# A change to a kernel

A Trainium2 kernel in raw Bass. Each change is traced through the code before it is run; then its result is given, and at the end why.

## The inputs

From the reference program:

~~~python
kernel_name = 'mk_prb_d2_jaxref_r8_92b0a2'
~~~

The reference program's inputs, by name, type and shape:

~~~text
L0_attn_x: float32 [1, 2048, 128]
L0_attn_norm_weight: float32 [128]
L0_attn_Wk: float32 [64, 128]
L0_attn_Wv: float32 [128, 128]
L0_attn_Wq: float32 [64, 128]
L0_attn_eta: float32 [64]
L0_attn_Wout: float32 [128, 128]
L0_ffn_w_gate: float32 [128, 16]
L0_ffn_w_noise: float32 [128, 16]
L0_ffn_W1: float32 [16, 128, 256]
L0_ffn_b1: float32 [16, 256]
L0_ffn_W2: float32 [16, 256, 128]
L0_ffn_b2: float32 [16, 128]
L1_attn_wq: float32 [1, 128, 128]
L1_attn_wk: float32 [1, 128, 128]
L1_attn_wv: float32 [1, 128, 128]
L1_attn_wo: float32 [128, 128]
L1_ffn_w1_w: float32 [512, 128]
L1_ffn_w1_s: float32 [512]
L1_ffn_w2_w: float32 [512, 128]
L1_ffn_w2_s: float32 [512]
L1_ffn_h1_w: float32 [512, 512]
L1_ffn_h1_s: float32 [512]
L1_ffn_h2_w: float32 [512, 512]
L1_ffn_h2_s: float32 [512]
L1_ffn_w3_w: float32 [128, 512]
L1_ffn_w3_s: float32 [128]
~~~

## The kernel

This version passes the check below. Parts that the changes do not touch are left out, as marked.

~~~python
from contextlib import ExitStack
import numpy as np
import concourse.bass as bass
from concourse import mybir
ALU = mybir.AluOpType
ACT = mybir.ActivationFunctionType
AX = mybir.AxisListType
F32 = mybir.dt.float32
I32 = mybir.dt.int32
F16, BF16 = mybir.dt.float16, mybir.dt.bfloat16
P = 128
T, D = 2048, 128
NT = T // P
F = 64
HALF = 16
S = T // HALF
L = 2 * HALF
W = S
# ... lines 19 to 21 left out
BANK = 512
# ... lines 23 to 32 left out
C_ID, C_CAUSAL, C_ONES, C_END = 0, 128, 256, 384
PAD = 32
RW = PAD + L + 4
R_G, R_T, R_X, R_Q, R_SQ, R_CD, R_D, R_C, R_R, R_B, R_S, R_P, R_E = 0, 1, 2, 4, 5, 6, 7, 9, 10, 12, 13, 16, 17
STEP = 3
SCAN = R_E + 1
FAR = 13
FAR_BANK = 4
# ... lines 41 to 48 stand in the diff
def shape_constants():
    c = np.zeros((P, C_END), np.float32)
    i = np.arange(P)
    c[:, C_ID:C_ID + P] = np.eye(P)
    c[:, C_CAUSAL:C_CAUSAL + P] = np.where(i[None, :] > i[:, None], -1e30, 0.0)
    c[:, C_ONES:C_ONES + P] = 1.0
    return c
# ... lines 56 to 58 left out
    def did(self, instruction):
        instruction.then_inc(self.semaphore, 1)
        self.n += 1
        return self.n
    def need(self, n):
        self.engine.wait_ge(self.semaphore, n + self.offset)
def program(nc, a, out):
    with ExitStack() as ctx:
        def sb(name, shape, dt=F32):
            return ctx.enter_context(nc.sbuf_tensor(name, shape, dt))
        def sem(name):
            return ctx.enter_context(nc.semaphore(name))
        x = sb("x", [P, NT, D])
        xn = sb("xn", [P, NT, D])
        xT = sb("xT", [P, T])
        con = sb("con", [P, C_END])
        ident = con[:, C_ID:C_ID + P]
        ones = con[:, C_ONES:C_ONES + P]
# ... lines 77 to 83 left out
        w2e = sb("w2e", [P, 2, D])
        b1e = sb("b1e", [P, 2])
        b2e = sb("b2e", [1, D])
        st = sb("st", [P, NT, 6])
        mv = sb("mv", [P, NT, 2])
        lnt = sb("lnt", [P, 7, NT])
# ... lines 90 to 93 left out
        arena = sb("arena", [P, 45000])
# ... lines 95 to 103 left out
        HT = take(2 * T).rearrange("p (h t) -> p h t", h=2)
# ... lines 105 to 114 left out
        QT, QE = take(T // 2), take(T // 2)
# ... lines 116 to 118 left out
        CC = take(3 * (L + 1) * L).rearrange("p (q j t) -> p q j t", q=3, j=L + 1)
        g_at = at[0]
        Crf = take(L * 4 * L)
# ... lines 122 to 125 left out
        Y = Yf.rearrange("p (l t) -> p l t", l=L)
        STf = take(SCAN * RW)
        ST = STf.rearrange("p (r t) -> p r t", t=RW)
        lane = take(10 * L).rearrange("p (r t) -> p r t", t=L)
        VB, MM, KD, FD, M2, MR, MZ, WJ, T0, T1 = range(10)
        VS = take(2 * L).rearrange("p (r t) -> p r t", r=2)
        VJ, SB = VS[:, 0, :], VS[:, 1, :]
        SG = take(L * SCAN).rearrange("p (j k) -> p j k", k=SCAN)
        HS = take(L + 1)
        AL = take(L)
# ... lines 136 to 149 left out
        OJF = [take((L - 1 - j) * HALF).rearrange("p (l t) -> p l t", t=HALF) for j in range(FAR, HALF)]
        GA, GY = (take(FAR * HALF).rearrange("p (l t) -> p l t", t=HALF) for _ in range(2))
# ... lines 152 to 196 left out
        mxs, nbs, rsum, rinv = (lnt[:, i, :] for i in range(2, 6))
        PS = ctx.enter_context(nc.psum_tensor("PS", [P, 8, BANK], F32))
        flag = sb("flag", [1, 1], I32)
        fits_flag = sb("fits_flag", [1, 1], I32)
        x_in = [sem(f"x_in{c}") for c in range(4)]
        early_in, eta_in, moe_in, late_in = sem("early_in"), sem("eta_in"), sem("moe_in"), sem("late_in")
        dve_order, act_order, pool_order, loop_order = (
            sem(n) for n in ("dve_order", "act_order", "pool_order", "loop_order"))
        var_ready, sd_ready = sem("var_ready"), sem("sd_ready")
        xr_ready, xn_ready, set_once, warm_set = sem("xr_ready"), sem("xn_ready"), sem("set_once"), sem("warm_set")
        xrt_done, xrt_act, xrt_dve = sem("xrt_done"), sem("xrt_act"), sem("xrt_dve")
        k_done, v_done, kphi_act, vx_ready = sem("k_done"), sem("v_done"), sem("kphi_act"), sem("vx_ready")
        vt_act, vt_dve = sem("vt_act"), sem("vt_dve")
        eta_set, k_ready, ku_ready, ku_act = sem("eta_set"), sem("k_ready"), sem("ku_ready"), sem("ku_act")
        vgram_done, vgram_act, gram_done, gram_act, gram_dve, lanes_done, lanes_act = (
            sem(n) for n in ("vgram_done", "vgram_act", "gram_done", "gram_act", "gram_dve", "lanes_done", "lanes_act"))
# ... lines 213 to 221 stand in the diff
        ao_done, x1_ready = sem("ao_done"), sem("x1_ready")
        token_ready, state_ready, pred_done, d2_ready, ss_done, s_ready = (
            sem(n) for n in ("token_ready", "state_ready", "pred_done", "d2_ready", "ss_done", "s_ready"))
        rows_ready, sum_done, sq_rows_ready, sq_done, var_s_ready, sd_s_ready = (
            sem(n) for n in ("rows_ready", "sum_done", "sq_rows_ready", "sq_done", "var_s_ready", "sd_s_ready"))
        gmt_done, gmt_act, gmw_done, gmw_act = (sem(n) for n in ("gmt_done", "gmt_act", "gmw_done", "gmw_act"))
        tab_in, small_in, h_in = sem("tab_in"), sem("small_in"), [sem(f"h_in{i}") for i in range(2)]
        var2_ready, sd2_ready, shift_ready, xn2_act, xn2_dve, xt2_done, xt2_act = (
            sem(n) for n in ("var2_ready", "sd2_ready", "shift_ready", "xn2_act", "xn2_dve", "xt2_done", "xt2_act"))
        wvo_done, wvo_act, turn_done, skip_done, skip_act, rope_dve, turned_dve, turned_pool = (
            sem(n) for n in ("wvo_done", "wvo_act", "turn_done", "skip_done", "skip_act", "rope_dve", "turned_dve", "turned_pool"))
        v1_done, v1_act = sem("v1_done"), sem("v1_act")
        s_done, bias_ready, p_ready, pt_done, pt_act, pv_done, pv_read = (
            sem(n) for n in ("s_done", "bias_ready", "p_ready", "pt_done", "pt_act", "pv_done", "pv_read"))
        z_done, tanh_ready, hA_ready = sem("z_done"), sem("tanh_ready"), sem("hA_ready")
        g1_done, g1_act, g2_done, g2_act, y_done, out_ready = (
            sem(n) for n in ("g1_done", "g1_act", "g2_done", "g2_act", "y_done", "out_ready"))
        scales_ready, mask_act = sem("scales_ready"), sem("mask_act")
        w16_ready, xh_act, xl_ready, gate_high, gate_low, wsq_act, wc_ready, tern_ready, rest_ready, low_ready = (
            sem(n) for n in ("w16_ready", "xh_act", "xl_ready", "gate_high", "gate_low", "wsq_act", "wc_ready", "tern_ready", "rest_ready", "low_ready"))
        sums_ready, sums_done, reach_ready, fits_ready, fits_done, fits_set = (sem(n) for n in ("sums_ready", "sums_done", "reach_ready", "fits_ready", "fits_done", "fits_set"))
        gw_in, gz_done, gt_ready, ga_ready, gh_done, gb_ready, gy_done, gy_read, net_order = (
            sem(n) for n in ("gw_in", "gz_done", "gt_ready", "ga_ready", "gh_done", "gb_ready", "gy_done", "gy_read", "net_order"))
        out_sem = sem("out_sem")
# ... lines 246 to 250 left out
        FULL = 3 * NT // 4
        SCORE_BANK = [gi % (3 if t < FULL else 4) for t in range(NT) for gi, _, _ in groups_of(t)]
# ... lines 253 to 273 left out
        BEHIND_AT = {4: (0,), 5: (1,), 6: (2,), 8: (3,), 9: (4,), 10: (5,)}
# ... lines 275 to 283 left out
        def _(sp):
# ... lines 285 to 290 left out
            sp.dma_start(w2e[:], a["L0_ffn_W2"][EXPERT].rearrange("(k p) o -> p k o", p=P)).then_inc(moe_in, 16)
            sp.dma_start(b1e[:], a["b1_by_partition"][EXPERT]).then_inc(moe_in, 16)
            sp.dma_start(b2e[:], a["L0_ffn_b2"][EXPERT:EXPERT + 1, :]).then_inc(moe_in, 16)
# ... lines 294 to 298 left out
            sp.dma_start(s3, a["L1_ffn_w3_s"].rearrange("(o d) -> o d", o=1).broadcast_to([P, D])).then_inc(small_in, 16)
# ... lines 300 to 302 left out
            sp.wait_ge(x1_ready, 4)
            sp.dma_start(h1S, a["h1_T"]).then_inc(h_in[0], 16)
            sp.wait_ge(turned_dve, 4)
            sp.wait_ge(turned_pool, 4)
            sp.dma_start(h2S, a["h2_T"]).then_inc(h_in[1], 16)
            for c in range(4):
# ... lines 309 to 314 stand in the diff
            with engine.If(agreed == 0):
                run()
        def network_general_path(engine, run):
            engine.wait_ge(fits_set, 1)
            fit = engine.value_load(fits_flag[0:1, 0:1], min_val=0, max_val=1)
            with engine.If(fit == 0):
                run()
        @block.tensor
        def _(pe):
            mm, tr = nc.tensor.matmul, nc.tensor.transpose
            def keep_warm(n, b):
                for _ in range(n):
                    mm(PS[:, b, :], warm[:, 0:P], warm[:, :], start=True, stop=True)
            pe.wait_ge(warm_set, 1)
            keep_warm(9, 7)
            pe.wait_ge(x_in[1], 16)
            keep_warm(4, 7)
            pe.wait_ge(var_ready, 1)
            keep_warm(3, 7)
            pe.wait_ge(early_in, 16 * 4)
            def turned_in(h):
                for n in range(8 * h, 8 * h + 8):
                    pe.wait_ge(xr_ready, n + 1)
                    i = tr(PS[:, n // 4, (n % 4) * P:(n % 4 + 1) * P], XR[:, n, :], ident)
# ... lines 339 to 402 left out
            i.then_inc(q_done, 1)
            pe.wait_ge(xn_ready, NT)
            for n in range(NT):
# ... lines 406 to 408 left out
                if n % 4 == 3:
                    i.then_inc(xnt_done, 1)
# ... lines 411 to 414 left out
            mm(PS[0:L, 7, F + 2 * D:F + 2 * D + 1], lane[:, MM, :], con[:, C_ID + LAST:C_ID + LAST + 1], start=True, stop=True).then_inc(last_done, 1)
            keep_warm(8, 6)
            pe.wait_ge(moe_in, 64)
            for h in range(2):
                for ch in range(4):
                    if h == 0:
                        pe.wait_ge(xnt_act, ch + 1)
                    if (h, ch) == (0, 0):
                        pe.wait_ge(qphi_act, 2)
# ... lines 424 to 426 left out
            def behind(k):
                sh = con[:, C_ID + 1:C_ID + 1 + P]
                b = BEHIND_BANK[k]
                if k == 0:
                    pe.wait_ge(tables_ready, 1)
                if k == 2:
                    pe.wait_ge(sb_ready, 1)
                if k == 3:
                    pe.wait_ge(near_ready, 1)
                if k >= 3:
                    pe.wait_ge(behind_act, (1, 2, 6)[k - 3])
# ... lines 438 to 440 left out
                elif k == 2:
                    n = HALF * HALF
                    mm(PS[:, b, 0:n], sh, CC[:, 0, 1:HALF + 1, 0:HALF], start=True, stop=True)
                    mm(PS[:, b, n:n + HALF], sh, ST[:, R_G, PAD:PAD + HALF], start=True, stop=True)
                    mm(PS[:, b, n + HALF:n + 4 * HALF], sh, ST[:, R_CD:R_B + 1:STEP, PAD:PAD + HALF], start=True, stop=True)
                    i = mm(PS[:, b, n + 4 * HALF:n + 6 * HALF], sh, VS[:, :, 0:HALF], start=True, stop=True)
                else:
                    n0 = BANK * (k - 3)
# ... lines 449 to 472 stand in the diff
                        h0 = F * (c % 2)
                        i = mm(PS[:, c, k * P:(k + 1) * P], QT[h0:h0 + F, (4 * two + k) * P:(4 * two + k + 1) * P], MW[h0:h0 + F, :], start=False, stop=(k == 3))
                        if k == 3:
                            i.then_inc(ao_done, 1)
# ... lines 477 to 487 stand in the diff
            mm(PS[0:L, 5, 0:1], SG[:, :, 1], con[:, C_ID + LAST:C_ID + LAST + 1], start=True, stop=True).then_inc(gcol_done, 1)
            keep_warm(1, 4)
            pe.wait_ge(rh_ready, 1)
            mm(PS[:, 6, HALF:HALF + 1], con[:, C_ID + LAST:C_ID + LAST + 1].broadcast_to([P, P]), rh[:, 1:2], start=True, stop=True).then_inc(rhb_done, 1)
            pe.wait_ge(c0_ready, 1)
            mm(PS[0:W - 1, 5, HALF:2 * HALF], con[0:W, C_ID + 1:C_ID + W], c0, start=True, stop=True).then_inc(shift_done, 1)
# ... lines 494 to 497 left out
            keep_warm(1, 4)
            pe.wait_ge(agree_ready, 1)
            mm(PS[0:1, 5, 1:2], agree[0:W - 1, :], con[0:W - 1, C_ONES:C_ONES + 1], start=True, stop=True).then_inc(count_done, 1)
            def general():
# ... lines 502 to 511 left out
                    mm(PS[:, 7, 1:2], ones[0:F, :], r2, start=True, stop=True).then_inc(sq_done, 1)
                pe.wait_ge(state_ready, T + 1)
                tr(PS[:, 4, 0:F], MS, con[0:F, C_ID:C_ID + F]).then_inc(gmt_done, 1)
                pe.wait_ge(gmt_act, 1)
                mm(PS[0:F, 7, 0:D], MT, woutT[:, :], start=True, stop=True).then_inc(gmw_done, 1)
                pe.wait_ge(gmw_act, 2)
                for c in range(4):
# ... lines 519 to 524 stand in the diff
                memory_output(two, 0, 4)
            keep_warm(4, 4)
            general_path(pe, general)
            keep_warm(2, 4)
            def normed(c):
                b = 4 * ((c + 1) % 2)
                pe.wait_ge(xn2_act, 2 * c + 2)
# ... lines 532 to 534 left out
                for n in range(4 * c, 4 * c + 4):
                    i = tr(PS[:, b, (n % 4) * P:(n % 4 + 1) * P], xn[:, n, :], ident)
# ... lines 537 to 686 left out
        def _(act):
            f = nc.scalar.activation
            o = Order(act, act_order)
            act.dma_start(con[:], a["shape_constants"]).then_inc(early_in, 16)
            act.dma_start(wkT[:], a["WkT"]).then_inc(early_in, 16)
            act.dma_start(wvT[:], a["WvT"]).then_inc(early_in, 16)
            def deviations_in(h):
                act.wait_ge(var_ready, h + 1)
                f(lnt[:, 0:2, 8 * h:8 * h + 8], lnt[:, 0:2, 8 * h:8 * h + 8], ACT.Sqrt).then_inc(sd_ready, 1)
            def values_out(ch):
                act.wait_ge(v_done, ch + 1)
                f(VT[:, ch * BANK:(ch + 1) * BANK], bank(ch), ACT.Copy).then_inc(vt_act, 1)
            def values_gram(r):
                b, s0, cnt = V_RUNS[r]
                act.wait_ge(vgram_done, r + 1)
                f(G[2 * L:3 * L, :, s0:s0 + cnt].rearrange("p j s -> p s j"), PS[0:L, b, 0:cnt * (HALF + 1)].rearrange("p (s j) -> p s j", s=cnt),
                  ACT.Copy).then_inc(vgram_act, 1)
            deviations_in(0)
            act.wait_ge(early_in, 16 * 4)
            for b in range(2):
                act.wait_ge(xrt_done, b + 1)
                f(xrT[:, b * BANK:(b + 1) * BANK], bank(b), ACT.Copy, scale=normw[:, 0:1]).then_inc(xrt_act, 1)
# ... lines 709 to 712 left out
            def keys(g):
# ... lines 714 to 716 left out
                f(e, e, ACT.Exp, scale=-1.0).then_inc(kphi_act, 1)
            def scaled_keys(g):
# ... lines 719 to 722 left out
                f(KU[:, c0:c1, 1, 0:HALF], KU[:, c0:c1, 0, 0:HALF], ACT.Copy, scale=etac[:, 0:1]).then_inc(ku_act, 1)
                f(KU[:, c0:c1 - 1, 1, HALF:L], KU[:, c0 + 1:c1, 0, 0:HALF], ACT.Copy, scale=etac[:, 0:1]).then_inc(ku_act, 1)
            def next_keys(h, g):
                c = K2 * (g + h)
                h0, h1 = slice(F * h, F * h + F), slice(F * (1 - h), F * (1 - h) + F)
                f(KU[h0, K2 * (g + 1) - 1, 0, HALF:L], KU[h1, c, 0, 0:HALF], ACT.Copy).then_inc(ku_act, 1)
                f(KU[h0, K2 * (g + 1) - 1, 1, HALF:L], KU[h1, c, 0, 0:HALF], ACT.Copy, scale=etac[h1, 0:1]).then_inc(ku_act, 1)
# ... lines 730 to 736 left out
            f(xrT[:, 2 * BANK:3 * BANK], bank(2), ACT.Copy, scale=normw[:, 0:1]).then_inc(xrt_act, 1)
# ... lines 738 to 750 left out
            for b, (r0, cnt) in enumerate(LANE_RUNS):
                act.wait_ge(lanes_done, b + 1)
                f(CC[:, 0:3, r0:r0 + cnt, :], PS[0:W, b, 0:cnt * 3 * L].rearrange("p (j q t) -> p q j t", q=3, t=L), ACT.Copy).then_inc(lanes_act, 1)
            zq = PS[:, 4:6, :].rearrange("p b c -> p (b c)")
            act.wait_ge(q_done, 1)
            f(QT, zq, ACT.Relu).then_inc(qphi_act, 1)
            n = o.did(f(QE, zq, ACT.Relu, scale=-1.0))
            o.need(n)
            f(QE, QE, ACT.Exp, scale=-1.0).then_inc(qphi_act, 1)
            def surprise(j):
                return SG[:, j, 1:SCAN:STEP]
            act.wait_ge(set_once, SET)
            act.wait_ge(lanes_act, 1)
            f(surprise(0), CC[:, 2, 1, 0:1].broadcast_to([W, SCAN // STEP]), ACT.Sqrt).then_inc(g_ready, 1)
            for ch in range(4):
                act.wait_ge(xnt_done, ch + 1)
                f(xT[:, ch * BANK:(ch + 1) * BANK], bank(ch), ACT.Copy).then_inc(xnt_act, 1)
            act.wait_ge(last_done, 2)
            f(U_LAST, PS[0:L, 7, 0:F], ACT.Copy).then_inc(last_act, 1)
            f(VW, PS[0:L, 7, F:F + D], ACT.Copy).then_inc(last_act, 1)
            f(WSUM, PS[0:L, 7, F + D:F + 2 * D], ACT.Copy).then_inc(last_act, 1)
            f(negm, PS[0:L, 7, F + 2 * D:F + 2 * D + 1], ACT.Copy, scale=-1.0).then_inc(last_act, 1)
# ... lines 773 to 778 stand in the diff
            def behind(k):
                act.wait_ge(behind_done, k + 1)
                b = BEHIND_BANK[k]
                if k < 2:
                    j0, j1 = ((0, 10), (10, HALF))[k]
                    f(Cr[:, HALF + j0:HALF + j1, 1:4, HALF:L], PS[:, b, 0:(j1 - j0) * 3 * HALF].rearrange("p (j r c) -> p j r c", r=3, c=HALF), ACT.Copy).then_inc(behind_act, 1)
                elif k == 2:
                    n = HALF * HALF
                    f(CC[:, 0, HALF + 1:L + 1, HALF:L], PS[:, b, 0:n].rearrange("p (j t) -> p j t", t=HALF), ACT.Copy).then_inc(behind_act, 1)
                    f(ST[:, R_G, PAD + HALF:PAD + L], PS[:, b, n:n + HALF], ACT.Copy).then_inc(behind_act, 1)
                    f(ST[:, R_CD:R_B + 1:STEP, PAD + HALF:PAD + L], PS[:, b, n + HALF:n + 4 * HALF].rearrange("p (r t) -> p r t", r=3), ACT.Copy).then_inc(behind_act, 1)
                    f(VS[:, :, HALF:L], PS[:, b, n + 4 * HALF:n + 6 * HALF].rearrange("p (r t) -> p r t", r=2), ACT.Copy).then_inc(behind_act, 1)
                else:
                    n0 = BANK * (k - 3)
                    n1 = min(n0 + BANK, NEAR)
                    f(OJN[1][:, n0:n1], PS[:, b, 0:n1 - n0], ACT.Copy).then_inc(behind_act, 1)
            for j in range(L):
                def of_scan(r):
                    c = PAD + j + 1 + 2 * (r - R_P)
                    return ST[:, R_P, c:c + 1]
                act.wait_ge(scan_ready, j + 1)
                f(HS[:, j + 1:j + 2], of_scan(R_E), ACT.Sqrt).then_inc(h_ready, 1)
                if j < L - 1:
                    f(ST[:, R_E, PAD + j + 1:PAD + j + 2], of_scan(R_E), ACT.Copy, scale=EPS_LN)
                    act.wait_ge(alpha_ready, j + 1)
                    act.wait_ge(h_ready, j + 1)
                    f(surprise(j + 1), HS[:, j + 1:j + 2].broadcast_to([W, SCAN // STEP]), ACT.Sqrt,
                      scale=of_scan(R_D), bias=AL[:, j:j + 1]).then_inc(g_ready, 1)
# ... lines 807 to 820 stand in the diff
            f(rhb, PS[:, 6, HALF:HALF + 1], ACT.Copy).then_inc(rhb_act, 1)
            act.wait_ge(mw_done, 1)
            act.wait_ge(rhb_act, 1)
            for h0 in (0, F):
                f(MW[h0:h0 + F, :], PS[0:F, 7, 0:D], ACT.Copy, scale=rhb[0:F, :]).then_inc(mw_act, 1)
            def general():
                with act.Fori(0, T) as t:
# ... lines 828 to 832 left out
                f(MT, PS[:, 4, 0:F], ACT.Copy).then_inc(gmt_act, 1)
                act.wait_ge(gmw_done, 1)
                for h0 in (0, F):
                    f(MW[h0:h0 + F, :], PS[0:F, 7, 0:D], ACT.Copy).then_inc(gmw_act, 1)
                act.wait_ge(ao_done, 8)
            general_path(act, general)
            def first_block(b):
                act.wait_ge(ao_done, b + 1)
                f(x[:, 4 * b:4 * b + 4, :].rearrange("p n d -> p (n d)"), bank(b), ACT.Copy).then_inc(x1_ready, 1)
            def deviations(c):
                piece = slice(4 * c, 4 * c + 4)
                act.wait_ge(var2_ready, c + 1)
                f(lnt[:, 1, piece], lnt[:, 0, piece], ACT.Sqrt).then_inc(sd2_ready, 1)
            def normed(c):
                act.wait_ge(x1_ready, max(c + 1, 2))
                act.wait_ge(shift_ready, c + 1)
                for n in range(4 * c, 4 * c + 2):
                    f(xn[:, n, :], x[:, n, :], ACT.Identity, scale=lnt[:, 1, n:n + 1], bias=lnt[:, 6, n:n + 1]).then_inc(xn2_act, 1)
            def transposed(c):
                act.wait_ge(xt2_done, c + 1)
                f(xT[:, c * BANK:(c + 1) * BANK], bank(4 * ((c + 1) % 2)), ACT.Copy).then_inc(xt2_act, 1)
            def high(c):
                f(xH[:, c * BANK:(c + 1) * BANK], xT[:, c * BANK:(c + 1) * BANK], ACT.Copy).then_inc(xh_act, 1)
# ... lines 856 to 871 left out
            for c in range(4):
# ... lines 873 to 875 left out
                f(qT1[0:ROT, cols], PS[0:ROT, b + 1, :], ACT.Copy).then_inc(skip_act, 1)
                f(kT1[0:ROT, cols], PS[ROT:P, b + 1, :], ACT.Copy).then_inc(skip_act, 1)
                if c == 0:
                    transposed(3)
                if c == 2:
                    act.wait_ge(xt2_act, 1)
                    high(0)
                    f(ident_b, ident, ACT.Copy).then_inc(mask_act, 1)
                    f(causal_b, con[:, C_CAUSAL:C_CAUSAL + P], ACT.Copy).then_inc(mask_act, 1)
            act.wait_ge(v1_act, 2)
            for c in range(2, 4):
                act.wait_ge(v1_done, c + 1)
                f(V1[:, 4 * c:4 * c + 4, :].rearrange("p n d -> p (n d)"), bank((4, 0, 5, 1)[c]), ACT.Copy).then_inc(v1_act, 1)
# ... lines 889 to 891 left out
            def tanh(u):
# ... lines 893 to 897 left out
                f(TH[u % 3], PS[:, GATE_BANK[u], 0:ZC], ACT.Tanh, scale=s1h[:, u % HT4:u % HT4 + 1]).then_inc(tanh_ready, 1)
            def weights(i):
# ... lines 900 to 908 left out
                f(WC[i % NWC], w, ACT.Square).then_inc(wsq_act, 1)
                if i >= 2:
# ... lines 911 to 913 left out
                    f(wH, w, ACT.Copy).then_inc(w16_ready, 1)
                    f(wL, w, ACT.Copy, scale=1.0 / LOW).then_inc(w16_ready, 1)
            def turned_back(t):
                for gi, c, cnt in groups_of(t):
                    act.wait_ge(pt_done, gi + 1)
                    f(PT[t % 2][:, c * P:(c + cnt) * P], PS[:, 4 + gi % 2, 0:cnt * P], ACT.Copy).then_inc(pt_act, 1)
                    yield
            for t in range(NT + 1):
# ... lines 922 to 926 left out
                if t < NT:
# ... lines 928 to 930 left out
                    for k, (gi, c, cnt) in enumerate(groups_of(t)):
                        if k >= 1:
                            next(copies, None)
                        f(Pr[t % 2][:, c * P:(c + cnt) * P], PS[:, SCORE_BANK[gi], 0:cnt * P], ACT.Exp,
                          scale=1.0 / D, bias=nbs[:, t:t + 1], accum_out=rsums[:, gi:gi + 1]).then_inc(p_ready, 1)
                for _ in copies:
                    pass
                for u in GATE_EARLY[t]:
                    if u < ACT_HIGH:
                        act.wait_ge(hA_ready, u + 1)
                        f(hAH[:, u % HT4, u // HT4 * ZC:(u // HT4 + 1) * ZC], ZA[u % NZ], ACT.Copy).then_inc(gate_high, 1)
# ... lines 942 to 945 left out
            for layer, (s_, done, read) in enumerate(((sh1, g1_done, g1_act), (sh2, g2_done, g2_act))):
# ... lines 947 to 949 left out
                for u in range(4 * HT4):
# ... lines 951 to 955 left out
                    f(FP[u % 4], bank(u % 8), ACT.Gelu, scale=s_[:, u % HT4:u % HT4 + 1])
                    f(high, bank(u % 8), ACT.Gelu, scale=s_[:, u % HT4:u % HT4 + 1]).then_inc(read, 1)
            def network():
                with act.Fori(0, 4) as c:
                    for m in range(HT4):
                        act.wait_ge(gz_done, c * HT4 + m + 1)
                        f(gT[:, m, :], bank(m), ACT.Tanh, scale=s1h[:, m:m + 1]).then_inc(gt_ready, 1)
                    for i, (b0, dst, s_) in enumerate(((0, gB, sh1), (4, gC, sh2))):
                        for m in range(HT4):
                            act.wait_ge(gh_done, c * 2 * HT4 + i * HT4 + m + 1)
                            f(dst[:, m, :], bank(b0 + m), ACT.Gelu, scale=s_[:, m:m + 1]).then_inc(gb_ready, 1)
            network_general_path(act, network)
        @block.gpsimd
        def _(pool):
            tt = nc.gpsimd.tensor_tensor
# ... lines 971 to 975 left out
            nc.gpsimd.memset(SG, 0.0).then_inc(set_once, 1)
            nc.gpsimd.memset(STf, 0.0).then_inc(set_once, 1)
            nc.gpsimd.memset(Crf, 0.0).then_inc(set_once, 1)
            nc.gpsimd.memset(Yf, 0.0).then_inc(set_once, 1)
            pool.wait_ge(set_once, 11)
            nc.gpsimd.memset(SG[:, :, 2:SCAN:STEP], 1.0).then_inc(set_once, 1)
            nc.gpsimd.memset(SG[:, :, 3:R_E:12], 1.0).then_inc(set_once, 1)
            nc.gpsimd.memset(ST[:, R_E, PAD:PAD + 1], EPS_LN).then_inc(set_once, 1)
# ... lines 984 to 995 stand in the diff
            o.need(o.did(nc.gpsimd.memset(low_scale, LOW)))
            pool.wait_ge(small_in, 16 * 13)
            pool.wait_ge(x1_ready, 4)
            for wH, wL, w in ((w1H, w1L, w1T), (w2H, w2L, w2T)):
                nc.gpsimd.tensor_copy(wH, w).then_inc(w16_ready, 1)
                nc.gpsimd.tensor_scalar(wL, w, 1.0 / LOW, None, ALU.mult).then_inc(w16_ready, 1)
            pool.wait_ge(w16_ready, 4)
            for c in range(4):
                cols = slice(c * BANK, (c + 1) * BANK)
                pool.wait_ge(rope_dve, 2 * c + 2)
                tt(kT1[ROT:P, cols], TURN[c % 2][ROT:P, 0, :], TURN[c % 2][ROT:P, 1, :], ALU.add).then_inc(turned_pool, 1)
            for c in range(4):
                cols = slice(c * BANK, (c + 1) * BANK)
# ... lines 1009 to 1011 left out
            def gate_parts(u):
                m, c = u % HT4, u // HT4
                cols = slice(c * ZC, (c + 1) * ZC)
# ... lines 1015 to 1018 left out
            def weights(i):
                pool.wait_ge(wsq_act, i + 1)
                o.need(o.did(tt(WC[i % NWC], WC[i % NWC], weights_of(i), ALU.mult)))
                tt(WC[i % NWC], WC[i % NWC], weights_of(i), ALU.subtract).then_inc(wc_ready, 1)
            for t in range(NT):
# ... lines 1024 to 1037 left out
        def _(dve):
# ... lines 1039 to 1041 left out
            R = [lane[:, i, :] for i in range(10)]
# ... lines 1043 to 1048 left out
            def variances_in(h):
# ... lines 1050 to 1054 left out
                v.tensor_scalar(lnt[:, 1, 8 * h:8 * h + 8], mv[:, 8 * h:8 * h + 8, 1], 1.0 + EPS_RMS, EPS_RMS * EPS_LN, ALU.mult, ALU.add).then_inc(var_ready, 1)
            def rms_normed(h):
# ... lines 1057 to 1059 left out
                for n in range(8 * h, 8 * h + 8):
                    v.tensor_scalar(XR[:, n, :], x[:, n, :], mv[:, n, 0:1], lnt[:, 1, n:n + 1], ALU.subtract, ALU.mult).then_inc(xr_ready, 1)
# ... lines 1062 to 1082 left out
            def keys(g):
# ... lines 1084 to 1086 left out
                v.scalar_tensor_tensor(out=KU[:, c0:c1, 0, 0:HALF], in0=z, scalar=0.0, in1=KE[:, c0 * HALF:c1 * HALF].rearrange("p (c i) -> p c i", i=HALF),
                                       op0=ALU.max, op1=ALU.add).then_inc(k_ready, 1)
# ... lines 1089 to 1094 left out
                for h in range(2):
                    h0 = slice(F * h, F * h + F)
# ... lines 1097 to 1101 left out
            for n in range(NT):
                v.tensor_scalar(xn[:, n, :], x[:, n, :], mv[:, n, 0:1], lnt[:, 0, n:n + 1], ALU.subtract, ALU.mult).then_inc(xn_ready, 1)
# ... lines 1104 to 1106 left out
                for h in range(2):
                    i = v.tensor_copy(*gram_lanes(r, h))
                i.then_inc(gram_dve, 1)
            aT, bT, V = (CC[:, q, 1:HALF + 1, :] for q in range(3))
            KAP, FUS, Dv = (CC[:, q, 0, :] for q in range(3))
            SQUARE = [W, HALF, L]
            def outer(dst, rows, columns):
# ... lines 1114 to 1121 stand in the diff
            did(v.tensor_tensor(R[FD], FUS, Dv, ALU.mult))
            did(v.tensor_tensor(R[KD], KAP, Dv, ALU.mult))
            did(v.tensor_scalar(R[WJ], Dv, float(1.0 / np.sqrt(D)), None, ALU.mult))
            last()
            v.tensor_scalar(R[MM], R[FD], 1.0 / N, None, ALU.mult).then_inc(mrow_ready, 1)
            did(v.tensor_scalar(R[MZ], R[FD], float(np.sqrt(D)) / N, None, ALU.mult))
            did(v.tensor_scalar(R[M2], R[FD], 2.0 / N, None, ALU.mult))
            did(v.tensor_scalar(R[MR], R[FD], -2.0 / N / N, None, ALU.mult))
            did(outer(O1, Dv, R[VB]))
            need(o.n - 1)
            did(outer(O2, R[M2], R[KD]))
            did(outer(O3, R[MR], R[FD]))
            did(outer(O4, R[MZ], KAP))
# ... lines 1135 to 1137 left out
            ab = did(v.tensor_tensor(TA, aT, V, ALU.mult))
            vc = did(v.scalar_tensor_tensor(out=VC, in0=V, scalar=2.0, in1=O1, op0=ALU.mult, op1=ALU.subtract))
            bv = did(v.tensor_tensor(TB, bT, V, ALU.mult))
            aw = did(v.tensor_tensor(TC, aT, R[WJ][:, 0:HALF].unsqueeze(2).broadcast_to(SQUARE), ALU.mult))
            did(v.tensor_copy(VJ[:, 0:HALF], diagonal(2)))
            need(vc)
            half = did(v.tensor_scalar(vc_diagonal, vc_diagonal, 0.5, None, ALU.mult))
            square = did(v.tensor_tensor(R[T1][:, 0:HALF], diagonal(0, 1), diagonal(0, 1), ALU.mult))
            did(v.scalar_tensor_tensor(out=Cr[:, 0:HALF, 1, 0:L - 1], in0=TA[:, :, 1:L], scalar=-2.0, in1=O2[:, :, 1:L], op0=ALU.mult, op1=ALU.add))
            need(bv)
            c1_ = did(v.scalar_tensor_tensor(out=Cr[:, 0:HALF, 3, :], in0=TB, scalar=2.0 / N, in1=O3, op0=ALU.mult, op1=ALU.add))
# ... lines 1149 to 1164 stand in the diff
                i = v.tensor_tensor(near(0, j), VC[:, j, j:HALF - 1].unsqueeze(2).broadcast_to(sh), aT[:, j, j + 2:HALF].unsqueeze(1).broadcast_to(sh), ALU.mult)
                (i.then_inc(near_ready, 1) if j == HALF - 3 else did(i))
            def far_shape(j):
                return [W, L - 1 - j, HALF]
            def far_factors(j):
# ... lines 1170 to 1175 stand in the diff
                dve.wait_ge(qphi_act, 2)
                for q in pieces:
                    part = slice(q * P, (q + 1) * P)
                    v.tensor_tensor(QT[:, part], QT[:, part], QE[:, part], ALU.add).then_inc(q_ready, 1)
            formed = added = o.n
            for j in range(L):
                sg = SG[:, j, 1:2]
# ... lines 1183 to 1185 left out
                end = HALF if j < FAR else L
                def of_scan(r):
                    c = PAD + j + 1 + 2 * (r - R_P)
                    return ST[:, R_P, c:c + 1]
                def near_pairs():
                    tail = (j // HALF + 1) * HALF
                    later = Y[:, j:tail - 1, j + 2:tail]
                    return did(v.scalar_tensor_tensor(out=later, in0=near(j // HALF, jb), scalar=sg, in1=later, op0=ALU.mult, op1=ALU.add))
                def row_of_squares():
                    need(added)
                    return did(v.tensor_tensor(Cr[:, j, 0, j + 1:end - 1], CC[:, 0, j + 1, j + 2:end], Y[:, j, j + 2:end], ALU.mult))
# ... lines 1197 to 1210 stand in the diff
                    break
                if j < FAR and end - j - 2 > 0:
# ... lines 1213 to 1236 stand in the diff
                    need(gy)
                    formed = did(v.tensor_reduce(ST[:, R_Q, PAD + HALF - 1:PAD + L - 1], GY.rearrange("p l t -> p t l"), AX.X, ALU.add))
                    diagonal_term()
                need(formed)
                rows = ST[:, R_Q:R_S + 1:STEP, PAD + j + 1:PAD + L]
                formed = did(v.scalar_tensor_tensor(out=rows, in0=Cr[:, j, :, j + 1:L], scalar=sg, in1=rows, op0=ALU.mult, op1=ALU.add))
                if n > 0 and j != FAR:
                    diagonal_term()
                if j < FAR:
                    if j >= N_FP:
                        dve.wait_ge(far_done, j - N_FP + 1)
                    vc_, a_ = far_factors(j)
                    v.scalar_tensor_tensor(out=FPf[j % N_FP][:, 0:(L - 1 - j) * HALF].rearrange("p (l t) -> p l t", t=HALF), in0=vc_, scalar=sg, in1=a_,
                                           op0=ALU.mult, op1=ALU.mult).then_inc(fp_ready, 1)
# ... lines 1251 to 1256 stand in the diff
            dve.wait_ge(h_ready, L)
            v.reciprocal(rh, HS[:, HALF:L + 1:HALF]).then_inc(rh_ready, 1)
            last()
            dve.wait_ge(rh_ready, 1)
            dve.wait_ge(sb_ready, 1)
            v.scalar_tensor_tensor(out=c0, in0=SG[:, 0:HALF, 1], scalar=rh[:, 0:1], in1=SB[:, 0:HALF], op0=ALU.mult, op1=ALU.mult).then_inc(c0_ready, 1)
            v.tensor_scalar(UW, U_LAST, gcol, None, ALU.mult).then_inc(uw_ready, 1)
            v.tensor_scalar(WM, con[0:L, C_ONES:C_ONES + F], gcol, negm, ALU.mult, ALU.mult).then_inc(uw_ready, 1)
            cc = did(v.scalar_tensor_tensor(out=c1, in0=SG[:, :, 1], scalar=rh[:, 1:2], in1=SB, op0=ALU.mult, op1=ALU.mult))
            need(cc)
            dve.wait_ge(shift_done, 1)
            did(v.tensor_tensor(c1[0:W - 1, HALF:L], c1[0:W - 1, HALF:L], PS[0:W - 1, 5, HALF:2 * HALF], ALU.subtract))
            last()
            did(v.tensor_reduce(bound, c1, AX.X, ALU.add, apply_absolute_value=True))
# ... lines 1271 to 1273 left out
            v.tensor_scalar(flag[:, :], PS[0:1, 5, 1:2], W - 1.5, None, ALU.is_ge).then_inc(flag_set, 1)
            def general():
# ... lines 1276 to 1284 left out
                with dve.Fori(0, T) as t:
# ... lines 1286 to 1290 left out
                    v.tensor_scalar(DIAG, ident, vt, None, ALU.mult).then_inc(token_ready, 1)
# ... lines 1292 to 1300 left out
                    v.tensor_reduce(rs, MS, AX.X, ALU.add).then_inc(rows_ready, 1)
# ... lines 1302 to 1306 left out
                    v.tensor_tensor_reduce(out=MQ, in0=MS, in1=MS, scale=1.0, scalar=0.0, op0=ALU.mult, op1=ALU.add, accum_out=r2).then_inc(sq_rows_ready, 1)
                    dve.wait_ge(sq_done, t + 1)
                    v.tensor_scalar(var, PS[0:F, 7, 1:2], 1.0 / N, EPS_LN, ALU.mult, ALU.add).then_inc(var_s_ready, 1)
# ... lines 1310 to 1326 left out
            def variances(c):
# ... lines 1328 to 1331 left out
                v.tensor_scalar(lnt[:, 0, 4 * c:4 * c + 4], mv[:, 4 * c:4 * c + 4, 1], EPS_LN, None, ALU.add).then_inc(var2_ready, 1)
            def shifts(c):
# ... lines 1334 to 1336 left out
                v.scalar_tensor_tensor(out=lnt[:, 6, piece], in0=mv[:, piece, 0], scalar=-1.0, in1=lnt[:, 1, piece], op0=ALU.mult, op1=ALU.mult).then_inc(shift_ready, 1)
            def normed(c):
                dve.wait_ge(x1_ready, max(c + 1, 2))
                for n in range(4 * c + 2, 4 * c + 4):
                    v.tensor_scalar(xn[:, n, :], x[:, n, :], mv[:, n, 0:1], lnt[:, 1, n:n + 1], ALU.subtract, ALU.mult).then_inc(xn2_dve, 1)
# ... lines 1342 to 1352 left out
            v.tensor_reduce(sums[:, 0:1], s12a, AX.X, ALU.add, apply_absolute_value=True).then_inc(sums_ready, 1)
            v.tensor_reduce(sums[:, 1:2], sh1, AX.X, ALU.add, apply_absolute_value=True).then_inc(sums_ready, 1)
            dve.wait_ge(tab_in, 32)
            for c in range(4):
# ... lines 1357 to 1366 left out
                v.tensor_tensor(qT1[ROT:P, cols], TURN[c % 2][0:ROT, 0, :], TURN[c % 2][0:ROT, 1, :], ALU.add).then_inc(turned_dve, 1)
# ... lines 1368 to 1496 left out
~~~

## The check

Each version is built for the chip and then run in the instruction-level simulator with its race detector on. The run must end, and the outputs must be finite and agree with the reference within bounds. A version can fail by a data race, a semaphore race, a deadlock, NaN or inf, wrong values, a read of memory that it has not written, or a refusal by the build. The simulator fills memory that was never written with NaN and refuses most reads of bytes that still belong to an earlier tile.

## Change 1, to the kernel above

~~~diff
--- before.py
+++ after.py
@@ -41,8 +41,9 @@
 N_FP = 3
 EH_LATE = 5
 SB_AT = 3
-Q_AT = 21
-EO_AT = (14, 18, 21, 24)
+Q_AT = 16
+EO_AT = (14, 17, 21)
+EO_EARLY = {7: (0, 1), FAR - 1: (1, 7)}
 SET = 14
 ACT_HIGH = 12
 WT_TILE = 9
@@ -213,9 +214,9 @@
         xnt_done, xnt_act, eh_done, eh_act = (sem(n) for n in ("xnt_done", "xnt_act", "eh_done", "eh_act"))
         q_done, qphi_act, q_ready = sem("q_done"), sem("qphi_act"), sem("q_ready")
         last_done, last_act, mrow_ready = (sem(n) for n in ("last_done", "last_act", "mrow_ready"))
-        b_ready, sb_ready, tables_ready, near_ready = (sem(n) for n in ("b_ready", "sb_ready", "tables_ready", "near_ready"))
+        sb_ready, tables_ready, near_ready = (sem(n) for n in ("sb_ready", "tables_ready", "near_ready"))
         scan_ready, h_ready, alpha_ready, g_ready = (sem(n) for n in ("scan_ready", "h_ready", "alpha_ready", "g_ready"))
-        fp_ready, far_done, xs_ready, behind_done, behind_act = (sem(n) for n in ("fp_ready", "far_done", "xs_ready", "behind_done", "behind_act"))
+        fp_ready, far_done, behind_done, behind_act = (sem(n) for n in ("fp_ready", "far_done", "behind_done", "behind_act"))
         gcol_done, rh_ready, rhb_done, rhb_act, uw_ready, mw_done, mw_act = (
             sem(n) for n in ("gcol_done", "rh_ready", "rhb_done", "rhb_act", "uw_ready", "mw_done", "mw_act"))
         c0_ready, shift_done, agree_ready, count_done, flag_set = (sem(n) for n in ("c0_ready", "shift_done", "agree_ready", "count_done", "flag_set"))
@@ -309,6 +310,9 @@
                 sp.wait_ge(out_ready, c + 1)
                 sp.dma_start(out_dram[:, 4 * c:4 * c + 4, :], fin[:, 4 * c:4 * c + 4, :]).then_inc(out_sem, 16)
             sp.wait_ge(out_sem, 64)
+        def of_tables(r):
+            return Crf[:, r * L:r * L + (HALF - 1) * (4 * L + 1) + 1:4 * L + 1]
+        STATICS = 8
         def general_path(engine, run):
             engine.wait_ge(flag_set, 1)
             agreed = engine.value_load(flag[0:1, 0:1], min_val=0, max_val=1)
@@ -449,24 +453,31 @@
                     n1 = min(n0 + BANK, NEAR)
                     i = mm(PS[:, b, 0:n1 - n0], sh, OJN[0][:, n0:n1], start=True, stop=True)
                 i.then_inc(behind_done, 1)
+            def expert_output(c, first=0, end=7):
+                whole = PS[:, c, :]
+                for part in range(first, end):
+                    if part == 0:
+                        mm(whole, ident, x[:, 4 * c:4 * c + 4, :].rearrange("p n d -> p (n d)"), start=True, stop=False)
+                    elif part == 1:
+                        mm(whole, ident, xn[:, 4 * c:4 * c + 4, :].rearrange("p n d -> p (n d)"), start=False, stop=False)
+                    elif part == 2:
+                        mm(whole, con[0:1, C_ONES:C_ONES + P], b2e[0:1, :].unsqueeze(1).broadcast_to([1, 4, D]), start=False, stop=False)
+                    else:
+                        n = 4 * c + part - 3
+                        for h in range(2):
+                            mm(PS[:, c, (n % 4) * P:(n % 4 + 1) * P], HT[:, h, n * P:(n + 1) * P], w2e[:, h, :], start=False, stop=False)
             pe.wait_ge(eh_act, 4)
             for j in range(FAR):
                 pe.wait_ge(fp_ready, j + 1)
                 mm(PS[:, FAR_BANK, j * HALF:(L - 1) * HALF], ident, FPf[j % N_FP][:, 0:(L - 1 - j) * HALF], start=(j == 0), stop=(j == FAR - 1)).then_inc(far_done, 1)
                 for k in BEHIND_AT.get(j, ()):
                     behind(k)
+                if j in EO_EARLY:
+                    pe.wait_ge(eh_act, 8)
+                    expert_output(0, *EO_EARLY[j])
             pe.wait_ge(small_in, 16 * 13)
             pe.wait_ge(behind_act, 9)
             mm(PS[:, 7, 0:D], wvT2, wo, start=True, stop=True).then_inc(wvo_done, 1)
-            pe.wait_ge(eh_act, 8)
-            def expert_output(c):
-                whole = PS[:, c, :]
-                pe.wait_ge(xs_ready, 4 * c + 4)
-                mm(whole, ident, xn[:, 4 * c:4 * c + 4, :].rearrange("p n d -> p (n d)"), start=True, stop=False)
-                mm(whole, con[0:1, C_ONES:C_ONES + P], b2e[0:1, :].unsqueeze(1).broadcast_to([1, 4, D]), start=False, stop=False)
-                for n in range(4 * c, 4 * c + 4):
-                    for h in range(2):
-                        mm(PS[:, c, (n % 4) * P:(n % 4 + 1) * P], HT[:, h, n * P:(n + 1) * P], w2e[:, h, :], start=False, stop=False)
             def memory_output(two, first, end):
                 for k in range(first, end):
                     for c in (2 * two, 2 * two + 1):
@@ -477,11 +488,7 @@
             for j in range(FAR + 1, L):
                 pe.wait_ge(scan_ready, j + 1)
                 if j in EO_AT:
-                    expert_output(EO_AT.index(j))
-                    if j == EO_AT[0]:
-                        pe.wait_ge(qphi_act, 2)
-                        mm(PS[:, 6, :], ident, QT[:, BANK:2 * BANK], start=True, stop=False)
-                        mm(PS[:, 6, :], ident, QE[:, BANK:2 * BANK], start=False, stop=True).then_inc(q_done, 1)
+                    expert_output(EO_AT.index(j) + 1)
                 elif EO_AT[-1] + 4 < j < L - 1:
                     keep_warm(4, 4)
             pe.wait_ge(g_ready, L)
@@ -519,6 +526,7 @@
                     expert_output(c)
                 for two in range(2):
                     memory_output(two, 0, 4)
+            keep_warm(1, 4)
             pe.wait_ge(mw_act, 2)
             pe.wait_ge(q_ready, 8)
             for two in range(2):
@@ -773,6 +781,13 @@
             def hidden(h, ch):
                 act.wait_ge(eh_done, 4 * h + ch + 1)
                 f(HT[:, h, ch * BANK:(ch + 1) * BANK], bank((4, 0)[h] + ch), ACT.Relu, bias=b1e[:, h:h + 1]).then_inc(eh_act, 1)
+            act.wait_ge(tables_ready, 1)
+            o.did(f(lane[:, VB, 0:HALF], of_tables(2), ACT.Square))
+            o.did(f(ST[:, R_C, PAD:PAD + HALF], of_tables(2), ACT.Copy, scale=2.0))
+            o.did(f(ST[:, R_B, PAD:PAD + HALF], of_tables(3), ACT.Copy, scale=0.5))
+            o.did(f(ST[:, R_CD, PAD:PAD + HALF], of_tables(1), ACT.Copy))
+            n = o.did(f(lane[:, T0, 0:HALF], of_tables(3), ACT.Relu, scale=0.5))
+            assert n == STATICS
             act.wait_ge(moe_in, 64)
             for u in range(8 - EH_LATE):
                 hidden(u // 4, u % 4)
@@ -807,14 +822,10 @@
                 if j < EH_LATE:
                     hidden((8 - EH_LATE + j) // 4, (8 - EH_LATE + j) % 4)
                 if j == SB_AT:
-                    act.wait_ge(b_ready, 1)
+                    act.wait_ge(act_order, STATICS)
                     f(SB[:, 0:HALF], lane[:, T0, 0:HALF], ACT.Sqrt).then_inc(sb_ready, 1)
-                for k in BEHIND_AT.get(j - 1, ()):
+                for k in BEHIND_AT.get(j - 2, ()):
                     behind(k)
-                if Q_AT <= j < Q_AT + 4:
-                    part = slice((j - Q_AT) * P, (j - Q_AT + 1) * P)
-                    act.wait_ge(q_done, 2)
-                    f(QT[:, BANK + part.start:BANK + part.stop], PS[:, 6, part], ACT.Copy).then_inc(q_ready, 1)
             act.wait_ge(wvo_done, 1)
             f(WVO, PS[:, 7, 0:D], ACT.Copy).then_inc(wvo_act, 1)
             act.wait_ge(rhb_done, 1)
@@ -984,12 +995,6 @@
             for ch in range(4):
                 values_in(pool, ch)
                 nc.gpsimd.tensor_copy(VX[:, 32 * ch:32 * ch + 32, 0:HALF], VT[:, ch * BANK:(ch + 1) * BANK].rearrange("p (s i) -> p s i", i=HALF)).then_inc(vx_ready, 1)
-            pool.wait_ge(xn_ready, NT)
-            o.did(nc.gpsimd.tensor_scalar(lnt[:, 2, :], lnt[:, 0, :], 1.0, None, ALU.add))
-            o.need(o.did(tt(lnt[:, 3, :], mv[:, :, 0], lnt[:, 0, :], ALU.mult)))
-            for n in range(NT):
-                pool.wait_ge(xnt_done, n // 4 + 1)
-                nc.gpsimd.tensor_scalar(xn[:, n, :], x[:, n, :], lnt[:, 2, n:n + 1], lnt[:, 3, n:n + 1], ALU.mult, ALU.subtract).then_inc(xs_ready, 1)
             def low_part(low, value, high, rest, cols):
                 o.need(o.did(tt(rest, value, high, ALU.subtract)))
                 return tt(low, rest, low_scale.broadcast_to([P, cols]), ALU.mult)
@@ -1114,8 +1119,6 @@
                 return v.tensor_tensor(dst, rows[:, 0:HALF].unsqueeze(2).broadcast_to(SQUARE), columns.unsqueeze(1).broadcast_to(SQUARE), ALU.mult)
             def diagonal(q, right=0):
                 return CC[:, q, 1:L + 1, :].rearrange("p j t -> p (j t)")[:, right:right + (HALF - 1) * (L + 1) + 1:L + 1]
-            def of_tables(r):
-                return Crf[:, r * L:r * L + (HALF - 1) * (4 * L + 1) + 1:4 * L + 1]
             vc_diagonal = VC.rearrange("p j t -> p (j t)")[:, 0:(HALF - 1) * (L + 1) + 1:L + 1]
             dve.wait_ge(lanes_act, 1)
             did(v.tensor_scalar(R[VB], Dv, 2.0 / D, None, ALU.mult))
@@ -1149,16 +1152,7 @@
             need(aw)
             v.tensor_tensor(Cr[:, 0:HALF, 2, 0:L - 1], TC[:, :, 1:L], O4[:, :, 1:L], ALU.subtract).then_inc(tables_ready, 1)
             need(c1_)
-            did(v.tensor_tensor(R[T1][:, 0:HALF], R[T1][:, 0:HALF], vc_diagonal, ALU.mult))
-            did(v.tensor_scalar(ST[:, R_B, PAD:PAD + HALF], of_tables(3), 0.5, None, ALU.mult))
-            did(v.tensor_copy(ST[:, R_CD, PAD:PAD + HALF], of_tables(1)))
-            dve.wait_ge(tables_ready, 1)
-            did(v.tensor_tensor(R[VB][:, 0:HALF], of_tables(2), of_tables(2), ALU.mult))
-            did(v.tensor_scalar(ST[:, R_C, PAD:PAD + HALF], of_tables(2), 2.0, None, ALU.mult))
-            v.tensor_scalar(R[T0][:, 0:HALF], of_tables(3), 0.5, 0.0, ALU.mult, ALU.max).then_inc(b_ready, 1)
-            need(o.n - 1)
-            did(v.tensor_tensor(ST[:, R_G, PAD:PAD + HALF], R[T1][:, 0:HALF], R[VB][:, 0:HALF], ALU.add))
-            statics = o.n
+            statics = did(v.tensor_tensor(R[T1][:, 0:HALF], R[T1][:, 0:HALF], vc_diagonal, ALU.mult))
             for j in range(HALF - 2):
                 n = HALF - 2 - j
                 sh = [W, n + 1, n]
@@ -1170,6 +1164,9 @@
                 return VC[:, j, j:L - 1].unsqueeze(2).broadcast_to(far_shape(j)), aT[:, j, HALF:L].unsqueeze(1).broadcast_to(far_shape(j))
             for j in range(FAR, HALF):
                 did(v.tensor_tensor(OJF[j - FAR], *far_factors(j), ALU.mult))
+            need(statics)
+            dve.wait_ge(act_order, STATICS)
+            did(v.tensor_tensor(ST[:, R_G, PAD:PAD + HALF], R[T1][:, 0:HALF], R[VB][:, 0:HALF], ALU.add))
             dve.wait_ge(near_ready, 1)
             last()
             def query_sums(*pieces):
@@ -1197,14 +1194,16 @@
                 def diagonal_term():
                     need(added)
                     did(v.tensor_tensor(ST[:, R_T, PAD + j + 1:PAD + j + 2], CC[:, 0, j + 2, j + 2:j + 3], Y[:, j + 1, j + 2:j + 3], ALU.mult))
-                ready = max(formed, added)
-                dve.wait_ge(g_ready, j + 1)
                 if j == HALF:
                     dve.wait_ge(behind_act, 9)
                 if j < FAR:
                     need(added)
+                    dve.wait_ge(g_ready, j + 1)
                     added = near_pairs()
-                need(ready)
+                    need(formed)
+                else:
+                    need(max(formed, added))
+                    dve.wait_ge(g_ready, j + 1)
                 c = PAD + j + 1 - 2 * R_P
                 v.tensor_tensor_scan(ST[:, R_P, c:c + 2 * SCAN - 1:2], SG[:, j, :], ST[:, :, PAD + j], 0.0, ALU.mult, ALU.add).then_inc(scan_ready, 1)
                 if j == L - 1:
@@ -1213,24 +1212,21 @@
                     formed = row_of_squares()
                 if j >= FAR and nb > 0:
                     added = near_pairs()
-                dve.wait_ge(scan_ready, j + 1)
+                if FAR < j < HALF:
+                    later = Y[:, j:L - 1, HALF:L]
+                    added = did(v.scalar_tensor_tensor(out=later, in0=OJF[j - FAR], scalar=sg, in1=later, op0=ALU.mult, op1=ALU.add))
                 if j == HALF - 1:
                     dve.wait_ge(behind_act, 6)
+                dve.wait_ge(scan_ready, j + 1)
                 v.scalar_tensor_tensor(out=AL[:, j:j + 1], in0=of_scan(R_E), scalar=VJ[:, j + 1:j + 2], in1=of_scan(R_SQ), op0=ALU.mult, op1=ALU.add).then_inc(alpha_ready, 1)
-                if FAR <= j < HALF:
-                    later = Y[:, j:L - 1, HALF:L]
-                    if j == FAR:
-                        ga = did(v.tensor_tensor(GA, aT[:, 0:FAR, HALF:L], SG[:, 0:FAR, 1:2].broadcast_to([W, FAR, HALF]), ALU.mult))
-                        query_sums(0, 1)
-                        dve.wait_ge(far_done, FAR)
-                        far_sums = PS[:, FAR_BANK, 0:(L - 1) * HALF].rearrange("p (l t) -> p l t", t=HALF)
-                        added = did(v.scalar_tensor_tensor(out=later, in0=OJF[0], scalar=sg, in1=far_sums[:, FAR:L - 1, :], op0=ALU.mult, op1=ALU.add))
-                        need(ga)
-                        gy = did(v.tensor_tensor(GY, GA, far_sums[:, 0:FAR, :], ALU.mult))
-                    else:
-                        need(added)
-                        added = did(v.scalar_tensor_tensor(out=later, in0=OJF[j - FAR], scalar=sg, in1=later, op0=ALU.mult, op1=ALU.add))
-                        query_sums(j - FAR + 1)
+                if j == FAR:
+                    ga = did(v.tensor_tensor(GA, aT[:, 0:FAR, HALF:L], SG[:, 0:FAR, 1:2].broadcast_to([W, FAR, HALF]), ALU.mult))
+                    query_sums(0, 1)
+                    dve.wait_ge(far_done, FAR)
+                    far_sums = PS[:, FAR_BANK, 0:(L - 1) * HALF].rearrange("p (l t) -> p l t", t=HALF)
+                    added = did(v.scalar_tensor_tensor(out=Y[:, j:L - 1, HALF:L], in0=OJF[0], scalar=sg, in1=far_sums[:, FAR:L - 1, :], op0=ALU.mult, op1=ALU.add))
+                    need(ga)
+                    gy = did(v.tensor_tensor(GY, GA, far_sums[:, 0:FAR, :], ALU.mult))
                 if j >= FAR and end - j - 2 > 0:
                     formed = row_of_squares()
                 if j == FAR:
@@ -1251,6 +1247,8 @@
                 need(formed)
                 formed = did(v.tensor_tensor(ST[:, R_X:R_SQ + 1:STEP, PAD + j + 1], ST[:, R_R, PAD + j + 1:PAD + j + 2].broadcast_to([W, 2]),
                                              ST[:, R_C:R_R + 1, PAD + j + 1], ALU.mult))
+                if Q_AT <= j < Q_AT + 6:
+                    query_sums(j - Q_AT + 2)
             dve.wait_ge(gcol_done, 1)
             dve.wait_ge(last_act, 4)
             did(v.tensor_copy(gcol, PS[0:L, 5, 0:1]))
~~~

### Trace

1. Hunks in order.
- Constants: `Q_AT` 21→16, `EO_AT` three entries, new `EO_EARLY` = {7: (0,1), 12: (1,7)}.
- Semaphores `b_ready`, `xs_ready` go.
- `of_tables` moves to program scope; `STATICS = 8`.
- TensorE: `expert_output` split into parts 0..6, reading `x` and `xn` separately; chunk 0 (bank 0) issued at j=7 and j=12; chunks 1..3 at j=14, 17, 21; the bank 6 sums of QT and QE go; one `keep_warm(1, 4)` added.
- ScalarE: five static ops into lane VB, T0 and ST rows R_C, R_B, R_CD; SB waits on `act_order`; `behind` runs at j-2; four QT copies go.
- GpSimd: the rewrite of `xn` goes.
- VectorE: statics mostly removed, R_G later, scan waits reordered, OJF steps for j=14, 15 earlier, all QT sums here.

2. Is the count 8 right? `assert n == STATICS` is a build check. The printed `did` calls on ScalarE are QE's one and the five new ones; two more must come from left-out lines. `keys(g)` has such lines before `f(e, e, ACT.Exp...)`, but its number of calls is not printed. The assert either holds or refuses the build; the lines do not show a mismatch.

3. Do the statics read finished tables? ScalarE waits `tables_ready` 1, incremented by VectorE's write of Cr row 2. Row 1 and row 3 (`c1_`) are issued earlier on VectorE, yet `need(aw)` names an older count, so no counted wait covers `c1_` there. Is the later increment enough? The Trainium skill's vector page describes a queue that is strict FIFO, where an instruction with no hold still follows its predecessor through the pipe; its warning concerns a following read on the same engine seeing stale data. Here the reader is another engine, after the later op completed. The kernel relies on the same implication at `i.then_inc(gram_dve, 1)`, where only the second of two copies increments. Closed on in-order completion.

4. Do the static writes collide? VB was last read by `outer(O1, Dv, R[VB])`; VC's op uses O1 and `need(vc)` precedes `tables_ready`. The ST memsets are covered by `act.wait_ge(set_once, SET)` earlier on ScalarE. Values: Square of table 2 equals the old product; scales 2.0 and 0.5 match; Relu with 0.5 equals max(0.5·b, 0). ST rows 6, 9, 12 match `R_CD:R_B + 1:STEP`.

5. Who reads these before they exist? VectorE takes `dve.wait_ge(act_order, STATICS)` before R_G's add, and `need(statics)` covers T1. `last()` then precedes the scans, so the j=0 scan of `ST[:, :, PAD]` is ordered. R_G now comes after the `near_ready` increment. TensorE's `behind(2)` at j=6 waits `sb_ready`, which ScalarE raises at j=3 after `scan_ready` 4, and that scan follows `last()`. R_G is covered, and the three ScalarE rows by its own wait for 8 before SB.

6. Can the new wait pair deadlock? ScalarE reaches the statics after `last_done` 2, which needs TensorE and `mrow_ready`. VectorE raises `mrow_ready` and `tables_ready` before its wait on `act_order`. `lanes_act` and `xn_ready` lie earlier still. No cycle.

7. Is bank 0 free at j=7? `hidden` uses bank 0 for u=4; the last, u=7, is read at ScalarE's j=4 (8-5+4=7). TensorE waits `eh_act` 8 at j=7, and VectorE's `fp_ready` 8 lies past j=4, so this neither stalls for ever nor collides.

8. Could `behind` land in bank 0 between j=7 and j=12? `BEHIND_BANK` is left out. The waits `(1, 2, 6)[k - 3]` fit three banks each used twice. Before the loop only `eh_act` 4 is waited for, freeing banks 4..7, and FAR uses 4. Bank 7's wvo product waits for `behind_act` 9. That suggests 5, 6, 7, but the assignment is not printed, so this stays a residual risk.

9. Is chunk 0 a whole accumulation? Part 0 at j=7 has start=True for the full bank; j=12 runs parts 1..6 with start=False: xn, bias, n=0..3. `memory_output` adds with start=False and stops at k=3. The FAR group open in bank 4 is another zero region. Chunk c at `EO_AT.index(j) + 1` gives 1, 2, 3, and the general path uses defaults 0..7.

10. Does x + xn equal the old value? Old: x(1+r) − mean·r. New: x + (x−mean)·r. Equal. Raw `x` is overwritten only by `first_block` after `ao_done` and after ScalarE's general path. Its loads are ordered for TensorE by `pe.wait_ge(xn_ready, NT)`, since VectorE read every x tile to raise that count. The operands are fp32 SBUF moving data of 512 columns, legal for one bank.

11. QT pieces: j=13 gives 0, 1; j=16..21 gives 2..7. Eight increments, all from VectorE, meet `q_ready` 8. QE and QT are ready by `qphi_act` 2. ScalarE no longer writes QT there.

12. ScalarE's `behind` at j=6, 7, 8, 10, 11, 12. TensorE's k=3 at j=8 wants 1 (given at j=6), k=4 at 9 wants 2 (j=7), k=5 at 10 wants 6 (j=8, four increments). The wait for 9 is met at j=12. VectorE wants 6 at j=15 and 9 at j=16. No cycle.

13. Scan ordering. For j<13: `need(added)`, g wait, near update, `need(formed)`. The last `formed` is the X/SQ op, issued after R_T's diagonal term, so it covers every VectorE-written column the scan reads; R_E comes ahead of `g_ready` on ScalarE. For j≥13 the max is needed before the scan.

14. OJF at j=14 lost its `need(added)`. At j=13 `added` is the far-sum write to `Y[:, 13:31, 16:32]`; the top of j=14 needs it. Near pairs at j=14 have columns 16:16, empty, and nothing at j=15. At j=15 the top needs j=14's write. `row_of_squares` follows with its own need. `sg` is covered by the g wait.

15. Warm matmuls in bank 4 now start at j=26; VectorE's last bank 4 read was at j=13, consumed before `scan_ready` 27. The added warm after `count_done` meets no reader. GpSimd loses two waits ahead of the `low_scale` memset; that buffer's place is left out, and later work waits `x1_ready` 4.

16. Weighing: no fault is met in the printed lines. The riskiest new access is bank 0 held open from j=7, closed by `pe.wait_ge(eh_act, 8)` provided `behind` stays off that bank; next is the ScalarE read of table 3, closed by in-order VectorE completion. Forecast: a pass, with bank choice and the `low_scale` placement as residual doubt.

Verdict before the run: it passes the check (chance of passing: 80 in 100).

### Result

The version passed the check. It also gave the right result on a Trainium2 chip.

## Why change 1 passed

A near version failed with a data race:

~~~text
RaceCondition: Single-core race (core 0)
READ(arena) without proper synchronization with prior op WRITE(arena) which is DVE instruction #114, but this READ is only synchronized with DVE instructions through #113.
Prior Instruction I-3368 : DVE TensorTensor wait:S[dve_order]>=57 out=[dt.float32@arena_set+38256:[[45000, 128], [1, 16]]] in=[dt.float32@arena_set+38256:[[45000, 128], [1, 16]], dt.float32@arena_set+31624:[[45000, 128], [33, 16]]] op=AluOpType.mult  update:S[dve_order]++1
[cut]
~~~

From that version to this one:

~~~diff
--- before.py
+++ after.py
@@ -1153,5 +1153,5 @@
             v.tensor_tensor(Cr[:, 0:HALF, 2, 0:L - 1], TC[:, :, 1:L], O4[:, :, 1:L], ALU.subtract).then_inc(tables_ready, 1)
             need(c1_)
-            did(v.tensor_tensor(R[T1][:, 0:HALF], R[T1][:, 0:HALF], vc_diagonal, ALU.mult))
+            statics = did(v.tensor_tensor(R[T1][:, 0:HALF], R[T1][:, 0:HALF], vc_diagonal, ALU.mult))
             for j in range(HALF - 2):
                 n = HALF - 2 - j
@@ -1165,4 +1165,5 @@
             for j in range(FAR, HALF):
                 did(v.tensor_tensor(OJF[j - FAR], *far_factors(j), ALU.mult))
+            need(statics)
             dve.wait_ge(act_order, STATICS)
             did(v.tensor_tensor(ST[:, R_G, PAD:PAD + HALF], R[T1][:, 0:HALF], R[VB][:, 0:HALF], ALU.add))
~~~

The easiest place to break is the R_G sum. VectorE multiplies `R[T1][:, 0:HALF]` by `vc_diagonal`; later it reads T1 and VB into `ST[:, R_G, PAD:PAD + HALF]`. VB now comes from ScalarE and is covered by `dve.wait_ge(act_order, STATICS)`. That wait does not cover the T1 product, which VectorE itself issues after the `tables_ready` increment. The old `need(o.n - 1)` covered T1 in the passing kernel and went with the moved block. Here `statics = did(...)` keeps T1's count and `need(statics)` waits for it.

The near version lacks exactly those two pieces. Its message names a DVE TensorTensor multiply whose output equals its first input and whose second input steps by 33, the diagonal of VC: the T1 product, instruction #114. The read is synchronized only through #113. The reader is cut from the message and is likely the R_G add.

The deciding rule is the checker's, from the message: a read needs a wait or an explicit drain covering the earlier write, on the same engine too. The vector page also says that DRAIN does not make a same-engine read-after-write safe, but reports that one intervening Vector op removed the staleness it measured. Many near and OJF products intervene here, so harm on a chip from the near version is unclear, and no chip run of it is shown.

The trace in hindsight. The forecast was right. Step 5 decided it: `need(statics)` covers T1, beside the ScalarE count for VB, and the near version's race confirms that this line is needed.

Step 3: "the Trainium skill's vector page describes a queue that is strict FIFO" is false; that statement stands on the PSUM and TensorE pages, while the vector page says an op that is not held starts earlier.

Step 2 rested on unprinted calls, step 8 on the unprinted `BEHIND_BANK`, step 15 on the unprinted place of `low_scale`. The pass settles the assert, and shows no conflict over bank 0 or `low_scale` in the simulated run. Recounted and correct: `hidden` ends at u=7 with j=4, `behind_act` totals 9, eight `q_ready` increments, warm matmuls from j=26.

To carry over. When part of a computation moves to another engine and a wait on that engine replaces the old one, check every operand of the remaining read: one still written by the reading engine needs that write covered by a wait or an explicit drain.
